# A change to a kernel

A Trainium2 kernel in raw Bass. Each change is traced through the code before it is run; then its result is given, and at the end why.

## The inputs

From the reference program:

~~~python
kernel_name = 'mk_gnn_resnorm_d4_gnn_r32_f0f7fb'
~~~

The reference program's inputs, by name, type and shape:

~~~text
x: float32 [3125, 64]
src: int32 [103125]
dst: int32 [103125]
edge_attr_3: float32 [103125, 3]
edge_attr_32: float32 [103125, 32]
edge_attr_64: float32 [103125, 64]
edge_weight: float32 [103125]
L0_gnn_w_proj: float32 [4, 64, 64]
L0_gnn_radial_score: float32 [4, 64]
L0_gnn_tangential_score: float32 [4, 64]
L0_gnn_radial_distance_scale: float32 []
L0_gnn_w_out: float32 [64, 64]
L1_gnn_w_l: float32 [3, 64, 64]
L1_gnn_b_l: float32 [3, 64]
L1_gnn_w_r: float32 [3, 64, 64]
L1_gnn_gamma: float32 [3, 64]
L1_gnn_beta: float32 [3, 64]
L1_gnn_w_res: float32 [64, 64]
L1_gnn_b_res: float32 [64]
L1_gnn_w_fc: float32 [64, 64]
L1_gnn_b_fc: float32 [64]
L2_gnn_WQ: float32 [64, 64]
L2_gnn_bQ: float32 [64]
L2_gnn_WK: float32 [64, 64]
L2_gnn_bK: float32 [64]
L2_gnn_WV: float32 [64, 64]
L2_gnn_bV: float32 [64]
L2_gnn_WO: float32 [64, 64]
L2_gnn_bO: float32 [64]
L2_gnn_We1: float32 [32, 32]
L2_gnn_be1: float32 [32]
L2_gnn_We2: float32 [32, 8]
L2_gnn_be2: float32 [8]
~~~

## The kernel

This version passes the check below. Parts that the changes do not touch are left out, as marked.

~~~python
import concourse.bass as bass
from concourse import mybir
from contextlib import ExitStack, contextmanager
F32 = mybir.dt.float32
BF16 = mybir.dt.bfloat16
F8 = mybir.dt.float8e4
F16 = mybir.dt.float16
I32 = mybir.dt.int32
ALU = mybir.AluOpType
ACT = mybir.ActivationFunctionType
AX = mybir.AxisListType.X
RMAX = bass.bass_isa.ReduceOp.max
P = 128
N, E, F = 3125, 103125, 64
NW = 25
NP = NW * P
FULLW, RESTW = N // P, N % P
H0, H2, DK = 4, 8, 8
# ... lines 19 to 22 left out
ED = 32
U = 5
TILES = -(-E // P)
TAIL0 = TILES * P - E
G = 3
TURN = 2 * G
TT = TILES + TURN
CH = -(-TT // P)
HW = 2 * NW
Q, QN = 4, 16
KEY = NW * QN
# ... lines 34 to 45 left out
MOST_EXACT = 15.0
# ... lines 47 to 86 left out
class Chain:
    def __init__(self, eng, sem, base=0):
        self.eng, self.sem, self.n, self.base = eng, sem, 0, base
    def __call__(self, ins):
        ins.then_inc(self.sem, 1)
        self.n += 1
        self.eng.wait_ge(self.sem, self.base + self.n)
# ... lines 94 to 97 left out
def node_linear(nc, ph, tag, src, weights, fin, fout, bias, dst, scale=None):
# ... lines 99 to 108 left out
            def _(pool):
                with pool.Fori(0, NW // U) as i:
                    pool.wait_ge(s_turned_ps, i + 1)
                    pool.tensor_copy(staged[:, :, :], src[:, bass.ds(i * U, U), 0:fin]).then_inc(s_staged, 1)
# ... lines 113 to 128 left out
            def _(act):
                act.sem_inc(s_turned, 1)
                act.sem_inc(s_out_ps, 1)
                with act.Fori(0, NW // U) as i:
                    act.wait_ge(s_turned_ps, i + 2)
                    act.wait_ge(s_out_ps, i + 1)
                    act.copy(turned[0:fin, :, :], turned_ps[0:fin, 0:U, :]).then_inc(s_turned, 1)
# ... lines 136 to 166 left out
def build(nc, a, out):
    with Phase(nc, "all") as whole:
# ... lines 169 to 190 left out
        over_most = sb("over_most", [P, 2])
# ... lines 192 to 205 left out
        most = sb("most", [P, H0 * H2])
# ... lines 207 to 225 left out
        def loop_windows(eng, body, before=None, after=None, again=None):
# ... lines 227 to 245 left out
                def _(sp):
                    if there:
                        sp.dma_start(spilled, kept).then_inc(s, 16)
                    else:
                        sp.dma_start(kept, spilled).then_inc(s, 16)
                    sp.wait_ge(s, 16)
            nc.all_engine_barrier()
        def node_iota(ph):
            iota = ph.sb("iota", [P, P])
            starts = ph.sb("starts", [P, NW])
            s = ph.sem("s_iota")
            with nc.Block() as block:
                @block.gpsimd
                def _(pool):
                    pool.iota(iota[:, :], [[1, P]], base=0, channel_multiplier=0,
                              allow_small_or_imprecise_dtypes=True).then_inc(s, 1)
                    pool.iota(starts[:, :], [[P, NW]], base=0, channel_multiplier=0,
                              allow_small_or_imprecise_dtypes=True).then_inc(s, 1)
                    pool.wait_ge(s, 2)
# ... lines 265 to 271 left out
                def _(sp):
                    sp.dma_start(src_i[:, :], src_kept).then_inc(s, 16)
                    sp.dma_start(dst_f[:, :], dst_kept).then_inc(s, 16)
                    sp.wait_ge(s, 32)
            nc.all_engine_barrier()
            return src_i, dst_f
        def edge_sums(ph, tag, table, weights, out, tables, iotas):
            src_i, dst_f = tables
            iota, starts = iotas
# ... lines 281 to 287 left out
            with Phase(nc, tag) as px:
                acc = px.ps("acc", [P, 2 * BANK])
                s_zero, s_used, s_idx, s_seen, s_rows, s_steps, s_ready, s_free = (
                    px.sem(n) for n in ("s_zero", "s_used", "s_idx", "s_seen", "s_rows", "s_steps", "s_ready", "s_free"))
                with nc.Block() as block:
# ... lines 293 to 304 left out
                    def _(dve):
# ... lines 306 to 308 left out
                        def body(w, t, v, end):
# ... lines 310 to 315 left out
                            dve.tensor_scalar(into[:, :], iota[:, :], rel[:, 0:1], None, ALU.is_equal).then_inc(s_steps, 1)
                            if weights is None:
                                dve.tensor_copy(values[:, 0:F], rows[:, :]).then_inc(s_steps, 1)
                            else:
                                of = weights[:, bass.ds(t, 1), :].squeeze(1)
# ... lines 321 to 347 left out
        def subtract_largest(ph, tag, scores, target, dst_f, iotas):
            iota, starts = iotas
# ... lines 350 to 356 left out
            with Phase(nc, tag) as px:
                s_steps, s_low, s_top, s_steps2, s_seen, s_matched = (
                    px.sem(n) for n in ("s_steps", "s_low", "s_top", "s_steps2", "s_seen", "s_matched"))
                def match(dve, w, t, s, n):
# ... lines 361 to 363 left out
                    dve.tensor_scalar(into[:, :], iota[:, :], rel[:, 0:1], None, ALU.is_equal).then_inc(s, 1)
                    dve.wait_ge(s, n + 1)
                with nc.Block() as block:
                    @block.gpsimd
                    def _(pool):
                        def body(w, t, v, end):
                            pool.wait_ge(s_low, v + 1)
                            pool.sem_inc(s_seen, 1)
                            pool.partition_all_reduce(tops[:, :, :].rearrange("p h n -> p (h n)"),
                                                      spread_out[:, :, :].rearrange("p h n -> p (h n)"), P, RMAX).then_inc(s_top, 1)
                        loop_windows(pool, body)
# ... lines 375 to 403 left out
        with Phase(nc, "first") as first:
# ... lines 405 to 409 left out
            with Borrowed(nc, "setup", flat) as ph:
                x_in = ph.sb("x_in", [P, NW, F])
                lens = ph.sb("lens", [P, TT])
                with Borrowed(nc, "strips", flat, ph.at) as pt:
# ... lines 414 to 419 left out
                    ramp_i = pt.sb("ramp_i", [P, HW * Q], I32)
                    strip = pt.sb("strip", [P, 4, HW * Q])
# ... lines 422 to 424 left out
                    touch = [pt.sb(f"touch{n}", [P, CH, HW * Q]) for n in range(3)]
                    reach = pt.sb("reach", [P, 2, HW * Q])
                    reach_all = pt.sb("reach_all", [P, 2, HW * Q])
# ... lines 428 to 433 left out
                    lo_i = pt.sb("lo_i", [P, HW * Q], I32)
# ... lines 435 to 440 left out
                        pt.sem(n) for n in ("s_zero", "s_ld", "s_pool", "s_ch", "s_floats", "s_turned", "s_reach", "s_all",
                                            "s_copied", "s_kept", "s_tables"))
                    def rows_of(ap):
                        return ap.rearrange("p (c i) -> p c i", i=P)
                    with nc.Block() as block:
                        @block.sync
                        def _(sp):
# ... lines 448 to 456 left out
                            with nc.allow_non_contiguous_dma("rows"):
# ... lines 458 to 465 left out
                        def _(pool):
                            step = Chain(pool, s_pool)
                            step(pool.memset(ident[:, :], 0.0))
                            step(pool.affine_select(out=ident[:, :], in_=ident[:, :], compare_op=ALU.not_equal, fill=1.0,
                                                    base=0, pattern=[[-1, P]], channel_multiplier=1))
                            step(pool.iota(ramp_i[:, :], [[QN, HW * Q]], base=0, channel_multiplier=0))
                            step(pool.tensor_copy(strip[:, 0, :], ramp_i[:, :]))
                            step(pool.iota(tile_i[:, :], [[P, CH]], base=1, channel_multiplier=1))
                            step(pool.tensor_copy(tile_f[:, 0, :], tile_i[:, :]))
                            step(pool.iota(sixes_i[:, :], [[TURN, MOST_TURNS]], base=0, channel_multiplier=0))
# ... lines 476 to 480 left out
                        def _(dve):
# ... lines 482 to 498 left out
                            def by_tile(ap):
                                return ap.unsqueeze(1).broadcast_to([P, CH, HW * Q])
                            step(dve.tensor_tensor(touch[0], over(ends[:, 0, :], HW * Q), by_tile(strip[:, 0, :]), ALU.is_ge))
                            step(dve.tensor_tensor(touch[1], over(ends[:, 1, :], HW * Q), by_tile(strip[:, 1, :]), ALU.is_le))
                            step(dve.tensor_tensor(touch[0], touch[0], touch[1], ALU.mult))
                            for n in range(2):
                                step(dve.tensor_tensor(touch[1 + n], touch[0], over(tile_f[:, n, :], HW * Q), ALU.mult))
# ... lines 506 to 523 left out
                            step(dve.tensor_reduce(half[:, 0, :], strip[:, 3, :].rearrange("p (w q) -> p w q", q=Q), AX, ALU.max))
# ... lines 525 to 528 left out
                            step(dve.tensor_reduce(win[:, 0, :], lo.rearrange("p (w q) -> p w q", q=2 * Q), AX, ALU.min))
                            step(dve.tensor_reduce(win[:, 1, :], top.rearrange("p (w q) -> p w q", q=2 * Q), AX, ALU.max))
# ... lines 531 to 547 left out
                            by_strip = lo.rearrange("p (w q) -> p w q", q=Q)
                            step(dve.tensor_tensor(by_strip, by_strip, over(half[:, 1, :], Q), ALU.min))
# ... lines 550 to 559 left out
                            los = lo_i[:, :].rearrange("p (w q) -> p q w", q=Q)
# ... lines 561 to 581 left out
                        def _(pe):
                            pe.wait_ge(s_f, 1)
                            pe.wait_ge(s_pool, 8)
                            for n in range(3):
                                for c in range(CH):
                                    last = nc.tensor.transpose(turn_ps[:, n, c * P:(c + 1) * P], row[:, n, c * P:(c + 1) * P],
                                                               ident[:, :])
                            last.then_inc(s_turned, 1)
                        @block.scalar
                        def _(act):
                            act.wait_ge(s_turned, 1)
                            act.copy(src_i[:, :], turn_ps[:, 0, 0:TT]).then_inc(s_copied, 1)
                            act.copy(dst_f[:, :], turn_ps[:, 1, 0:TT]).then_inc(s_copied, 1)
                            act.copy(lens[:, :], turn_ps[:, 2, 0:TT]).then_inc(s_copied, 1)
# ... lines 596 to 612 left out
                with nc.Block() as block:
                    @block.sync
                    def _(sp):
# ... lines 616 to 619 left out
                        with nc.allow_non_contiguous_dma("rows"):
# ... lines 621 to 624 left out
                    def _(dve):
                        step = Chain(dve, s_ch)
                        dve.wait_ge(s_ld, 96)
                        for n in range(2):
                            step(dve.tensor_tensor(prod[:, :, :], w_proj[:, :, :], score[:, n].rearrange("p (h f) -> p h f", f=F), ALU.mult))
                            step(dve.tensor_reduce(u[:, n * H0:(n + 1) * H0], prod[:, :, :], AX, ALU.add))
                        step(dve.tensor_scalar(neg_c[:, :], neg_c[:, :], -1.0, None, ALU.mult))
                        step(dve.tensor_scalar(lens[:, :], lens[:, :], neg_c[:, 0:1], None, ALU.mult))
                node_linear(nc, lambda nc, tag: Borrowed(nc, tag, flat, ph.at), "l0", x_in, u[:, :], F, A0, None, logits)
                with nc.Block() as block:
                    @block.sync
                    def _(sp):
                        sp.wait_ge(s_less, 1)
                        with nc.allow_non_contiguous_dma("table rows"):
# ... lines 639 to 645 left out
                    def _(pool):
                        pool.wait_ge(s_top, 1)
                        pool.partition_all_reduce(top_all[:, :, :].rearrange("p a n -> p (a n)"),
                                                  top[:, :, :].rearrange("p a n -> p (a n)"), P, RMAX).then_inc(s_all, 1)
# ... lines 650 to 691 left out
            with Phase(nc, "edges0") as ph:
                no_rows = ph.sb("no_rows", [P, P], F16)
                ramp = ph.sb("ramp", [P, KEY], F16)
                places = ph.sb("places", [P, P], BF16)
                nodes = ph.sb("nodes", [P, P])
                strip_key = ph.sb("strip_key", [P, Q])
                idx = ph.sb("idx", [P, 2 * TURN], I32)
                rows = ph.sb("rows", [P, 2 * TURN, ROW0])
                low = ph.sb("low", [P, 2, Q, P], BF16)
                cell = ph.sb("cell", [P, 2, Q, KEY], BF16)
# ... lines 702 to 704 left out
                hidden = ph.sb("hidden", [P, 4, P])
                bias_out = ph.sb("bias_out", [P, 4, 4 * H2])
                most_new = ph.sb("most_new", [P, 4 * H2])
                w1 = ph.sb("w1", [P, P])
                w2 = ph.sb("w2", [P, 4 * H2])
                b1 = ph.sb("b1", [P, 1])
                radial_out = ph.sb("radial_out", [P, ROW0])
                cells_ps = ph.ps("cells_ps", [P, Q, BANK])
# ... lines 713 to 717 left out
                over_bias = ph.sb("over_bias", [P, 1])
                over_now = ph.sb("over_now", [P, 2])
# ... lines 720 to 722 left out
                s_w, s_zero, s_iota, s_strip, s_idx, s_seen, s_fro, s_into, s_half, s_landed = (
                    ph.sem(n) for n in ("s_w", "s_zero", "s_iota", "s_strip", "s_idx", "s_seen", "s_one_hots", "s_into",
                                        "s_half_done", "s_landed"))
                s_attr, s_attr_ps, s_attr_t, s_hid_ps, s_hid, s_bias_ps, s_bias, s_most, s_bias_st = (
                    ph.sem(n) for n in ("s_attr", "s_attr_ps", "s_attr_t", "s_hidden_ps", "s_hidden", "s_bias_ps", "s_bias",
                                        "s_most", "s_bias_stored"))
                s_evac, s_radial, s_radial_st, s_seen_act = (
# ... lines 730 to 766 stand in the diff
                    return bias_kept[first_row, :].rearrange("(s p j) h -> p s (j h)", p=P, j=4)
                with nc.Block() as block:
# ... lines 769 to 774 stand in the diff
                                pool.wait_ge(s_half, 4 * i + g + 1)
                                pool.sem_inc(s_seen, 1)
                                for j in range(G):
                                    n = G * g + j
                                    pool.indirect_dma_start(rows[:, n, :], None, table0,
                                                            bass.IndirectOffsetOnAxis(ap=idx[:, n:n + 1], axis=0)).then_inc(s_rows[g], 16)
                    @block.sync
# ... lines 782 to 787 stand in the diff
                                sp.sem_inc(s_landed, 1)
                    @block.vector
                    def _(dve):
# ... lines 791 to 796 stand in the diff
                            dve.tensor_reduce(tans[:, col, :].squeeze(1), tan_ps[:, 0:3 * TAN].rearrange("p (n c) -> p c n", n=3), AX,
                                              ALU.add).then_inc(s_tan_read, 1)
                        def read_over(n, other):
                            dve.wait_ge(s_over, n + 1)
                            dve.sem_inc(s_seen_dve, 1)
                            dve.tensor_tensor(over_most[:, other:other + 1], over_most[:, other:other + 1], over_now[:, other:other + 1],
                                              ALU.max).then_inc(s_over_read, 1)
                        dve.sem_inc(s_into, 1)
                        with dve.Fori(0, NW) as w:
                            for side in range(2):
                                hw = dve.snap(2 * w + side)
# ... lines 808 to 817 left out
                                if side == 0:
                                    dve.tensor_scalar(nodes[:, :], nodes[:, :], float(P), None, ALU.add).then_inc(s_strip, 1)
                                dve.tensor_scalar(strip_key[:, :], strip_key[:, :], float(Q * KEY), None, ALU.add).then_inc(s_strip, 1)
                                dve.wait_ge(s_strip, 3 * w + 2 + side)
                                dve.sem_inc(s_seen_dve, 1)
                                with dve.Fori(cum, end) as v:
                                    done = dve.snap(v - cum)
                                    here = dve.snap(rlo + TURN * done)
                                    base = least(dve, here, TILES)
# ... lines 827 to 829 left out
                                    tiles = [[in_range(dve.snap(lo[q] + 2 * done + h), 0, TT - 1, "strips stay within the tiles") for q in range(Q)]
                                             for h in range(2)]
                                    at_once(dve, base, base_next, slot_next, *tiles[0], *tiles[1])
                                    for h in range(2):
# ... lines 834 to 838 left out
                                        for q in range(Q):
                                            dve.tensor_scalar(low[:, h, q, :], places[:, :], src_low[:, bass.ds(tile[q], 1)], None, ALU.is_equal)
                                            last = dve.tensor_scalar(cell[:, h, q, :], ramp[:, :], strip_key[:, q:q + 1],
                                                                     key[:, bass.ds(tile[q], 1)], ALU.add, ALU.is_equal)
                                        last.then_inc(s_fro, 1)
                                        for j in range(G):
                                            t = dve.snap(base + h * G + j)
                                            last = dve.tensor_scalar(into_w[:, h, j, :], nodes[:, :], dst_f[:, bass.ds(t, 1)],
                                                                     weight[:, bass.ds(t, 1)], ALU.is_equal, ALU.mult)
                                        last.then_inc(s_into, 1)
                                dve.wait_ge(s_bias, 2 * w + side + 1)
                                dve.tensor_reduce(most_new[:, :], bias_out[:, :, :].rearrange("p s c -> p c s"), AX, ALU.max).then_inc(s_most, 1)
                                dve.wait_ge(s_most, 2 * w + side + 1)
                                dve.tensor_tensor(most[:, :], most[:, :], most_new[:, :], ALU.max).then_inc(s_most_all, 1)
                                read_tan(2 * w + side, bass.ds(hw, 1))
                                read_over(2 * w + side, 1 - side)
                        for n in range(HW, HW + 3):
                            read_tan(n, slice(n, n + 1))
                        read_over(HW, 1)
                        for b in range(3):
                            dve.wait_ge(s_bias, HW + 1 + b)
                            dve.wait_ge(s_most_all, HW + b)
                            dve.tensor_reduce(most_new[:, :], bias_out[:, :, :].rearrange("p s c -> p c s"), AX, ALU.max).then_inc(s_most, 1)
                            dve.wait_ge(s_most, HW + b + 1)
                            dve.tensor_tensor(most[:, :], most[:, :], most_new[:, :], ALU.max).then_inc(s_most_all, 1)
                        dve.wait_ge(s_most_all, HW + 3)
                    @block.tensor
                    def _(pe):
# ... lines 867 to 877 left out
                        def to_hidden(m):
                            pe.wait_ge(s_attr_t, m + 2)
                            pe.wait_ge(s_hid, m + 1)
                            nc.tensor.matmul(hidden_ps[:, :, :], w1[:, :], attr_t[:, :, :], start=True, stop=True).then_inc(s_hid_ps, 1)
                        def to_bias(m):
                            pe.wait_ge(s_hid, m + 1)
                            pe.wait_ge(s_bias, m + 1)
                            for s in range(4):
                                last = nc.tensor.matmul(bias_ps[:, s, 0:4 * H2], hidden[:, s, :], w2[:, :], start=True, stop=True)
                            last.then_inc(s_bias_ps, 1)
                        def tan(n, side, blocks):
                            pe.wait_ge(s_tan_read, n + 1)
                            if side == 0:
                                pe.wait_ge(s_kept, 32 * blocks + 32)
                            pe.sem_inc(s_seen_pe, 1)
                            for c in range(NW):
                                last = nc.tensor.matmul(tan_ps[:, 0:3 * TAN], last_count[:, c, :],
# ... lines 895 to 900 stand in the diff
                                hw = pe.snap(2 * w + side)
                                cum, end = turn_range(pe, bass.ds(hw, 1))
                                turn_attr(2 * w + side)
                                pe.wait_ge(s_evac, 2 * w + side + 1)
                                for q in range(Q):
                                    nc.tensor.matmul(cells_ps[:, q, 0:KEY], no_rows[:, :], ramp[:, :], start=True, stop=True)
                                if side == 0:
                                    pe.wait_ge(s_radial, w + 1)
                                    nc.tensor.matmul(radial_ps[:, 0:ROW0], no_rows[:, :], ramp[:, 0:ROW0], start=True, stop=True)
                                with pe.Fori(cum, end) as v:
                                    slot = pe.snap((v & 1) * TURN)
                                    for h in range(2):
                                        pe.wait_ge(s_fro, 2 * v + h + 1)
                                        for q in range(Q):
                                            nc.tensor.matmul(cells_ps[:, q, 0:KEY], low[:, h, q, :], cell[:, h, q, :], start=False, stop=True,
# ... lines 916 to 920 left out
                                                                    rows[:, bass.ds(slot + h * G + j, 1), :].squeeze(1),
                                                                    start=False, stop=True, skip_group_check=True)
                                        last.then_inc(s_half, 1)
# ... lines 924 to 936 stand in the diff
                        act.sem_inc(s_attr_t, 1)
                        act.sem_inc(s_bias, 1)
                        def load_attr(first_edge):
# ... lines 940 to 943 left out
                        def silu(m):
                            act.wait_ge(s_hid_ps, m + 1)
                            act.wait_ge(s_bias_ps, m + 1)
                            act.activation(hidden[:, :, :], hidden_ps[:, :, :], ACT.Silu, bias=b1[:, 0:1]).then_inc(s_hid, 1)
                        def keep_bias(m, first_row):
                            act.wait_ge(s_bias_ps, m + 1)
                            act.wait_ge(s_most, m + 1)
                            act.wait_ge(s_bias_st, 16 * m + 16)
                            act.copy(bias_out[:, :, :], bias_ps[:, :, 0:4 * H2]).then_inc(s_bias, 1)
# ... lines 953 to 958 stand in the diff
                        act.sem_inc(s_over, 1)
                        with act.Fori(0, NW) as w:
                            for side in range(2):
                                hw = act.snap(2 * w + side)
                                cum, end = turn_range(act, bass.ds(hw, 1))
                                keep_attr(2 * w + side)
                                load_attr(bass.ds(least(act, act.snap((hw + 1) * BATCH), E - BATCH), BATCH))
                                act.wait_ge(s_half, 2 * end + 4)
                                if side == 0:
                                    act.wait_ge(s_kept, 32 * w + 32)
                                act.sem_inc(s_seen_fp8, 1)
                                mine = this_count[:, :, side * HALF:(side + 1) * HALF]
                                act.copy(mine.rearrange("p c (q d) -> p q c d", d=QN),
                                         cells_ps[:, :, 0:KEY].rearrange("p q (c d) -> p q c d", d=QN), saturate=True).then_inc(s_evac, 1)
                                if side == 1:
# ... lines 974 to 977 left out
                                silu(2 * w + side)
                                keep_bias(2 * w + side, bass.ds(hw * BATCH, BATCH))
                                act.wait_ge(s_evac, 2 * w + side + 2)
                                act.wait_ge(s_over_read, 2 * w + side + 1)
                                act.sem_inc(s_seen_fp8, 1)
                                act.activation(over_by[:, :, :], mine, ACT.Relu, bias=over_bias[:, 0:1],
                                               accum_out=over_now[:, side:side + 1]).then_inc(s_over, 1)
                                if side == 1:
# ... lines 986 to 991 left out
                        keep_bias(HW, slice(HW * BATCH, HW * BATCH + BATCH))
                        keep_bias(HW + 1, slice(BATCH + E - BATCH, BATCH + E))
                        act.wait_ge(s_bias_st, 16 * (HW + 3))
                        act.dma_start(bias_kept[BATCH + (TILES - 1) * P:BATCH + TILES * P, :].rearrange("(p j) h -> p (j h)", j=4),
                                      bias_out[3 * P // 4:P, 3, :]).then_inc(s_bias_st, 16)
# ... lines 997 to 1016 left out
        with Phase(nc, "heads") as first:
            mean = first.sb("mean", [P, NW, F])
            w_out = first.sb("w_out", [F, F])
            with Phase(nc, "heads0") as ph:
# ... lines 1021 to 1039 left out
                s_ld, s_w, s_zero, s_ch, s_msg, s_mps, s_msg_t, s_mean, s_mean_sb, s_clean, s_tps, s_y_t, s_lin, s_xn, s_var, s_rstd = (
# ... lines 1041 to 1046 left out
                def blocks(g):
                    return slice(g * U, (g + 1) * U)
                with nc.Block() as block:
                    @block.sync
                    def _(sp):
                        with nc.allow_non_contiguous_dma("rows"):
                            sp.dma_start(x[:, 0:FULLW, :], by_node(a["x"][0:FULLW * P])).then_inc(s_ld, 16)
                            for g in range(GR):
# ... lines 1055 to 1058 left out
                                if g == 0:
# ... lines 1060 to 1062 left out
                                    sp.dma_start(w_heads[:, :, :], wh).then_inc(s_w, 16)
                                    sp.dma_start(w_out[:, :], a["L0_gnn_w_out"]).then_inc(s_w, 16)
                    @block.gpsimd
                    def _(pool):
                        pool.memset(minus_half[:, :], -0.5).then_inc(s_init, 1)
                        pool.tensor_copy(ident16[:, :], ident[:, :]).then_inc(s_init, 1)
                        pool.wait_ge(s_init, 2)
                        pool.wait_ge(s_deg, 1)
                        pool.partition_all_reduce(deg_top[:, 1:2], deg_top[:, 0:1], P, RMAX).then_inc(s_deg_all, 1)
                        for g in range(GR):
                            rstd_group(pool, st, g, s_var, s_rstd)
# ... lines 1074 to 1096 left out
                    def _(pe):
# ... lines 1098 to 1104 left out
                        def means(g):
# ... lines 1106 to 1108 left out
                            else:
                                pe.wait_ge(s_w, 32)
# ... lines 1111 to 1137 left out
                    def _(dve):
                        step = Chain(dve, s_ch)
                        dve.memset(x[:, NW - 1, :], 0.0).then_inc(s_zero, 1)
                        dve.tensor_reduce(deg_top[:, 0:1], over_most[:, :], AX, ALU.max).then_inc(s_deg, 1)
# ... lines 1142 to 1197 left out
            def exact_first_layer():
                with Borrowed(nc, "exact0", flat) as ph:
# ... lines 1200 to 1214 left out
                    with nc.Block() as block:
                        @block.sync
                        def _(sp):
                            sp.wait_ge(s_zero, 1)
                            with nc.allow_non_contiguous_dma("single edges"):
# ... lines 1220 to 1254 left out
                    with nc.Block() as block:
                        @block.vector
                        def _(dve):
                            dve.tensor_scalar(score[:, :, :], score[:, :, :], 0.0, None, ALU.min).then_inc(s_neg, 1)
                        @block.scalar
                        def _(act):
                            act.wait_ge(s_neg, 1)
                            act.activation(score[:, :, :], score[:, :, :], ACT.Exp).then_inc(s_exp, 1)
                    edge_sums(ph, "sums0", a["x"], score, sums, tables, iotas)
                    with nc.Block() as block:
                        @block.vector
                        def _(dve):
# ... lines 1267 to 1271 left out
                            for k in range(A0):
                                part = sums[:, :, k * F:(k + 1) * F]
                                step(dve.tensor_tensor(part, part, over(den[:, :, k], F), ALU.mult))
# ... lines 1275 to 1278 left out
                            for k in range(H0):
                                part = sums[:, :, k * F:(k + 1) * F]
                                step(dve.tensor_tensor(part, part, twice[:, :, :], ALU.subtract))
# ... lines 1282 to 1284 left out
                    with nc.Block() as block:
                        @block.vector
                        def _(dve):
                            dve.tensor_tensor(mean[:, :, :], mean[:, :, :], part_mean[:, :, :], ALU.add).then_inc(s_ch3, 1)
                            dve.wait_ge(s_ch3, 1)
                    nc.all_engine_barrier()
                    counts_to_dram(ph, False)
            with nc.If(nc.values_load(flags[0:1, 0:1], min_val=0, max_val=1) > 0):
                nc.all_engine_barrier()
                with Phase(nc, "again") as ph:
                    s_zero, s_ld = ph.sem("s_zero"), ph.sem("s_ld")
                    with nc.Block() as block:
                        @block.vector
                        def _(dve):
                            dve.memset(x[:, NW - 1, :], 0.0).then_inc(s_zero, 1)
                        @block.sync
                        def _(sp):
                            sp.wait_ge(s_zero, 1)
                            with nc.allow_non_contiguous_dma("rows"):
                                sp.dma_start(x[:, 0:FULLW, :], by_node(a["x"][0:FULLW * P])).then_inc(s_ld, 16)
                                sp.dma_start(x[0:RESTW, FULLW, :], a["x"][FULLW * P:N]).then_inc(s_ld, 16)
                            sp.wait_ge(s_ld, 32)
                exact_first_layer()
                nc.all_engine_barrier()
                with Borrowed(nc, "nodes0", flat, COUNTS) as ph:
# ... lines 1310 to 1312 left out
                    with nc.Block() as block:
                        @block.vector
                        def _(dve):
                            step = Chain(dve, s_ch2)
                            step(dve.tensor_tensor(tmp[:, :, :], mean[:, :, :], mean[:, :, :], ALU.is_equal))
                            step(dve.memset(y[:, :, :], 0.0))
                            step(dve.copy_predicated(y[:, :, :], tmp[:, :, :].bitcast(I32), mean[:, :, :]))
                            step(dve.tensor_scalar(mean[:, :, :], y[:, :, :], 3.4028234e38, -3.4028234e38, ALU.min, ALU.max))
                    node_linear(nc, lambda nc, tag: Borrowed(nc, tag, flat, ph.at), "out0", mean, w_out[:, :], F, F, None, y)
                    norm = Norm(ph, "norm", stat, minus_half)
                    with nc.Block() as block:
                        @block.gpsimd
                        def _(pool):
                            norm.on_gpsimd(pool)
                        @block.vector
                        def _(dve):
                            step = Chain(dve, s_ch3)
                            step(dve.scalar_tensor_tensor(y[:, :, :], x[:, :, :], 2.0, y[:, :, :], ALU.mult, ALU.add))
                            norm.on_vector(step, dve, y[:, :, :], x[:, :, :], tmp[:, :, :])
# ... lines 1332 to 1334 left out
        def sum_over_edges(tag, h, dst, start):
            with Borrowed(nc, tag, flat, start) as ph:
                tables, iotas = edge_tables(ph), node_iota(ph)
                s_st = ph.sem("s_st")
                with nc.Block() as block:
                    @block.sync
                    def _(sp):
                        with nc.allow_non_contiguous_dma("table rows"):
                            sp.dma_start(by_node(table_h), h).then_inc(s_st, 16)
                        sp.wait_ge(s_st, 16)
# ... lines 1345 to 1347 left out
        def wipe_counts(ph):
            s_wiped = ph.sem("s_wiped")
            with nc.Block() as block:
                @block.vector
                def _(dve):
                    dve.memset(flat[:, :], 0.0).then_inc(s_wiped, 1)
                    dve.wait_ge(s_wiped, 1)
# ... lines 1355 to 1372 left out
        def slow_rounds(q3, norms):
            with Borrowed(nc, "slow", flat) as ph:
# ... lines 1375 to 1383 left out
                part = ph.sb("part", [P, NW, F])
# ... lines 1385 to 1401 left out
                    def _(dve):
                        step = Chain(dve, s_ch)
                        dve.wait_ge(s_ld, 16 * 16)
                        step(dve.tensor_scalar(inv_deg[:, :], deg[:, :], 1.0, None, ALU.max))
                        step(dve.reciprocal(inv_deg[:, :], inv_deg[:, :]))
                        step(dve.tensor_scalar(stat[:, 0, :], deg[:, :], 1.0, None, ALU.min))
                        step(dve.tensor_tensor(inv_deg[:, :], inv_deg[:, :], stat[:, 0, :], ALU.mult))
                        step(dve.tensor_copy(h_in, x[:, :, :]))
# ... lines 1410 to 1414 left out
                        def _(dve):
                            step = Chain(dve, s_ch)
                            step(dve.tensor_tensor(cat[:, :, 0:F], cat[:, :, 0:F], over(inv_deg[:, :], F), ALU.mult))
# ... lines 1418 to 1422 left out
                        def _(pool):
                            norm.on_gpsimd(pool)
                        @block.vector
                        def _(dve):
                            def each(n):
                                return vecs[:, n, :].unsqueeze(1).broadcast_to([P, NW, F])
                            step = Chain(dve, s_ch)
                            norm.on_vector(step, dve, y[:, :, :], y[:, :, :], tmp[:, :, :])
                            step(dve.tensor_tensor(y[:, :, :], y[:, :, :], each(3 + r), ALU.mult))
                            step(dve.tensor_tensor(y[:, :, :], y[:, :, :], each(6 + r), ALU.add))
                            step(dve.tensor_scalar(y[:, :, :], y[:, :, :], 0.0, None, ALU.max))
# ... lines 1434 to 1440 left out
                        def _(dve):
                            step = Chain(dve, s_ch)
                            step(dve.tensor_tensor(h_in, y[:, :, :], residual, ALU.add))
# ... lines 1444 to 1448 left out
                    def _(pool):
                        norm.on_gpsimd(pool)
                    @block.vector
                    def _(dve):
                        step = Chain(dve, s_ch)
                        step(dve.tensor_tensor(y[:, :, :], y[:, :, :], x[:, :, :], ALU.add))
                        norm.on_vector(step, dve, y[:, :, :], x[:, :, :], tmp[:, :, :])
# ... lines 1456 to 1461 left out
                    def _(sp):
                        with nc.allow_non_contiguous_dma("table rows"):
                            sp.dma_start(by_node(table_kv), kv[:, :, :]).then_inc(s_st, 16)
                            sp.wait_ge(s_q, 1)
                            sp.dma_start(by_node(table_q), y[:, :, :]).then_inc(s_st, 16)
                        sp.wait_ge(s_st, 32)
# ... lines 1468 to 1478 left out
        with Phase(nc, "attention") as layer:
# ... lines 1480 to 1583 left out
                    def _(pool):
                        pool.memset(q3[:, NW, :, :], 0.0).then_inc(s_init, 1)
                        pool.memset(half[:, :], 0.5).then_inc(s_init, 1)
                        for e in range(LR + GR):
                            rstd_group(pool, st, e, s_var, s_rstd)
# ... lines 1589 to 1739 left out
                    def _(pool):
                        pool.wait_ge(s_top, 1)
                        pool.partition_all_reduce(top_all[:, :], top[:, :], P, RMAX).then_inc(s_all, 1)
                        pool.wait_ge(s_bound, 1)
                        pool.tensor_tensor(bound[:, :], bound[:, :], half[:, :], ALU.pow).then_inc(s_root, 1)
# ... lines 1745 to 1757 left out
            def attend(tag, clamped):
                with Phase(nc, tag) as ph:
# ... lines 1760 to 1762 left out
                    nodes = ph.sb("nodes", [P, P])
# ... lines 1764 to 1792 left out
                    with nc.Block() as block:
                        @block.gpsimd
                        def _(pool):
                            pool.iota(nodes[:, :], [[1, P]], base=0, channel_multiplier=0,
                                      allow_small_or_imprecise_dtypes=True).then_inc(s_init, 1)
                            pool.iota(starts[:, :], [[P, NW + 1]], base=0, channel_multiplier=0,
                                      allow_small_or_imprecise_dtypes=True).then_inc(s_init, 1)
# ... lines 1800 to 1810 left out
                        def _(sp):
                            sp.dma_start(src_i[:, :], src_kept).then_inc(s_ld, 16)
                            sp.dma_start(dst_f[:, :], dst_kept).then_inc(s_ld, 16)
                            with sp.Fori(0, NW) as w:
                                cum, end, hw = of_window(sp, w)
                                rlo = sp.snap(load_word(sp, 2, bass.ds(hw, 1)) >> TILE_BIT)
                                with sp.Fori(cum, end) as v:
                                    for g in range(4):
                                        if g % 2 == 0:
                                            base = least(sp, sp.snap(rlo + 2 * TURN * (v - cum) + g * G), TILES)
# ... lines 1821 to 1835 left out
                        def _(dve):
# ... lines 1837 to 1841 left out
                            def next_idx(base, g):
                                dve.tensor_copy(idx[:, g * G:(g + 1) * G], src_i[:, bass.ds(base + (g % 2) * G, G)]).then_inc(s_idx, 1)
# ... lines 1844 to 2038 left out
                        def _(dve):
                            dve.memset(lift[:, :], 0.0).then_inc(s_zero, 1)
                        @block.sync
                        def _(sp):
                            with nc.allow_non_contiguous_dma("rows"):
                                for t0 in range(0, TT, TT // 4):
                                    sp.dma_start(bias_kept[BATCH + t0 * P:BATCH + (t0 + TT // 4) * P, :].rearrange("(t p) h -> p t h", p=P),
                                                 bias[:, t0:t0 + TT // 4, :]).then_inc(s_new, 16)
                            sp.wait_ge(s_new, 64)
# ... lines 2048 to 2056 left out
                    def _(pool):
                        pool.wait_ge(s_low, 1)
                        pool.partition_all_reduce(low[:, 1:2], low[:, 0:1], P, RMAX).then_inc(s_all, 1)
                    @block.vector
                    def _(dve):
                        step = Chain(dve, s_ch)
                        step(dve.tensor_scalar(seen[:, :, :], attn[:, :, F:F + H2], SMALLEST, None, ALU.is_lt))
                        step(dve.tensor_tensor(seen[:, :, :], seen[:, :, :], over(deg[:, :], H2), ALU.mult))
                        dve.tensor_reduce(low[:, 0:1], seen[:, :, :].rearrange("p w h -> p (w h)"), AX, ALU.max).then_inc(s_low, 1)
                        dve.wait_ge(s_all, 1)
                        step(dve.tensor_scalar(low[:, 2:3], low[:, 1:2], 0.0, None, ALU.is_gt))
                        step(dve.tensor_copy(flags[:, 2:3], low[:, 2:3]))
# ... lines 2069 to 2075 left out
            with Phase(nc, "last") as ph:
# ... lines 2077 to 2097 left out
                with nc.Block() as block:
# ... lines 2099 to 2113 left out
                    def _(act):
                        for g in range(GR):
                            act.wait_ge(s_tps, g + 1)
                            if g:
                                act.wait_ge(s_lin, g)
                            act.copy(turned[0:F, :, :], turned_ps[0:F, 0:U, :]).then_inc(s_turned, 1)
# ... lines 2120 to 2162 left out
                    def _(dve):
                        step = Chain(dve, s_ch)
                        def shares(g):
                            bs = slice(g * U, (g + 1) * U)
                            part = attn[:, bs, 0:F].rearrange("p u (h d) -> p u h d", d=DK)
                            step(dve.tensor_scalar(rden[:, :, :], attn[:, bs, F:F + H2], TINY, None, ALU.max))
                            step(dve.reciprocal(rden[:, :, :], rden[:, :, :]))
                            dve.tensor_tensor(part, part, rden[:, :, :].unsqueeze(3).broadcast_to([P, U, H2, DK]), ALU.mult).then_inc(s_attn, 1)
# ... lines 2171 to 2208 left out
                            def _(pool):
                                norm.on_gpsimd(pool)
                            @block.vector
                            def _(dve):
                                step = Chain(dve, s_ch2)
                                step(dve.tensor_tensor(total[:, :, :], total[:, :, :], extra[:, :, :], ALU.add))
                                norm.on_vector(step, dve, total[:, :, :], total[:, :, :], square[:, :, :])
                                dve.sem_inc(s_res, 1)
                            @block.sync
                            def _(sp):
                                sp.wait_ge(s_res, 1)
                                with nc.allow_non_contiguous_dma("rows"):
                                    sp.dma_start(by_node(out[0:FULLW * P]), total[:, 0:FULLW, :]).then_inc(s_again, 16)
                                    sp.dma_start(out[FULLW * P:N], total[0:RESTW, FULLW, :]).then_inc(s_again, 16)
                                sp.wait_ge(s_again, 32)
# ... lines 2224 to 2244 left out
~~~

## The check

Each version is built for the chip and then run in the instruction-level simulator with its race detector on. The run must end, and the outputs must be finite and agree with the reference within bounds. A version can fail by a data race, a semaphore race, a deadlock, NaN or inf, wrong values, a read of memory that it has not written, or a refusal by the build. The simulator fills memory that was never written with NaN and refuses most reads of bytes that still belong to an earlier tile.

## Change 1, to the kernel above

~~~diff
--- before.py
+++ after.py
@@ -730,37 +730,6 @@
                     ph.sem(n) for n in ("s_cells_read", "s_radial_read", "s_radial_stored", "s_seen_act"))
                 s_seen_dve, s_most_all = ph.sem("s_seen_dve"), ph.sem("s_most_all")
                 s_rows = [ph.sem(f"s_rows{g}") for g in range(4)]
-                with nc.Block() as block:
-                    @block.gpsimd
-                    def _(pool):
-                        pool.memset(w1[:, :], 0.0).then_inc(s_zero, 1)
-                        pool.memset(w2[:, :], 0.0).then_inc(s_zero, 1)
-                        pool.memset(hidden[:, :, :], 0.0).then_inc(s_zero, 1)
-                        pool.memset(bias_out[:, :, :], 0.0).then_inc(s_zero, 1)
-                        pool.memset(most[:, :], 0.0).then_inc(s_zero, 1)
-                        pool.memset(no_rows[:, :], 0.0).then_inc(s_zero, 1)
-                        pool.iota(ramp[:, :], [[1, KEY]], base=0, channel_multiplier=0,
-                                  allow_small_or_imprecise_dtypes=True).then_inc(s_zero, 1)
-                        pool.iota(places[:, :], [[1, P]], base=0, channel_multiplier=0,
-                                  allow_small_or_imprecise_dtypes=True).then_inc(s_zero, 1)
-                        pool.iota(nodes[:, :], [[1, P]], base=-P, channel_multiplier=0,
-                                  allow_small_or_imprecise_dtypes=True).then_inc(s_zero, 1)
-                        pool.iota(strip_key[:, :], [[KEY, Q]], base=-Q * KEY, channel_multiplier=0,
-                                  allow_small_or_imprecise_dtypes=True).then_inc(s_zero, 1)
-                        pool.memset(over_bias[:, :], -MOST_EXACT).then_inc(s_zero, 1)
-                        pool.memset(over_now[:, :], 0.0).then_inc(s_zero, 1)
-                        pool.memset(over_most[:, :], 0.0).then_inc(s_zero, 1)
-                        pool.wait_ge(s_zero, 13)
-                    @block.sync
-                    def _(sp):
-                        sp.wait_ge(s_zero, 2)
-                        with nc.allow_non_contiguous_dma("weights"):
-                            for k in range(4):
-                                part = slice(k * ED, (k + 1) * ED)
-                                sp.dma_start(w1[part, part], a["L2_gnn_We1"]).then_inc(s_w, 16)
-                                sp.dma_start(w2[part, k * H2:(k + 1) * H2], a["L2_gnn_We2"]).then_inc(s_w, 16)
-                                sp.dma_start(b1[part, :], a["L2_gnn_be1"].rearrange("(f a) -> f a", a=1)).then_inc(s_w, 16)
-                        sp.wait_ge(s_w, 16 * 12)
                 def attr_rows(first_edge):
                     return a["edge_attr_32"][first_edge, :].rearrange("(s p j) f -> p s (j f)", p=P, j=4)
                 def bias_rows(first_row):
@@ -769,6 +738,14 @@
                     @block.gpsimd
                     def _(pool):
                         pairs = in_range(load_word(pool, 0, slice(HW, HW + 1)), 1, NW * TILES, "half of all turns")
+                        pool.iota(places[:, :], [[1, P]], base=0, channel_multiplier=0,
+                                  allow_small_or_imprecise_dtypes=True).then_inc(s_iota, 1)
+                        pool.iota(ramp[:, :], [[1, KEY]], base=0, channel_multiplier=0,
+                                  allow_small_or_imprecise_dtypes=True).then_inc(s_iota, 1)
+                        pool.iota(strip_key[:, :], [[KEY, Q]], base=-Q * KEY, channel_multiplier=0,
+                                  allow_small_or_imprecise_dtypes=True).then_inc(s_iota, 1)
+                        pool.iota(nodes[:, :], [[1, P]], base=-P, channel_multiplier=0,
+                                  allow_small_or_imprecise_dtypes=True).then_inc(s_iota, 1)
                         with pool.Fori(0, pairs) as i:
                             for g in range(4):
                                 pool.wait_ge(s_idx, 4 * i + g + 1)
@@ -782,6 +759,13 @@
                     def _(sp):
                         pairs = in_range(load_word(sp, 0, slice(HW, HW + 1)), 1, NW * TILES, "half of all turns")
                         sp.sem_inc(s_landed, 4)
+                        sp.wait_ge(s_zero, 2)
+                        with nc.allow_non_contiguous_dma("weights"):
+                            for k in range(4):
+                                part = slice(k * ED, (k + 1) * ED)
+                                sp.dma_start(w1[part, part], a["L2_gnn_We1"]).then_inc(s_w, 16)
+                                sp.dma_start(w2[part, k * H2:(k + 1) * H2], a["L2_gnn_We2"]).then_inc(s_w, 16)
+                                sp.dma_start(b1[part, :], a["L2_gnn_be1"].rearrange("(f a) -> f a", a=1)).then_inc(s_w, 16)
                         with sp.Fori(0, pairs) as i:
                             for g in range(4):
                                 sp.wait_ge(s_rows[g], 16 * G * i + 16 * G)
@@ -791,6 +775,11 @@
                         first_base = in_range(dve.snap(load_word(dve, 2, slice(0, 1)) >> TILE_BIT), 0, TILES, "first tile")
                         for h in range(2):
                             dve.tensor_copy(idx[:, h * G:(h + 1) * G], src_i[:, bass.ds(first_base + h * G, G)]).then_inc(s_idx, 1)
+                        for of in (w1[:, :], w2[:, :], no_rows[:, :], over_now[:, :], over_most[:, :], hidden[:, :, :], bias_out[:, :, :], most[:, :]):
+                            dve.memset(of, 0.0).then_inc(s_zero, 1)
+                        dve.memset(over_bias[:, :], -MOST_EXACT).then_inc(s_zero, 1)
+                        dve.wait_ge(s_zero, 9)
+                        dve.wait_ge(s_iota, 4)
                         def read_tan(n, col):
                             dve.wait_ge(s_tan, n + 1)
                             dve.sem_inc(s_seen_dve, 1)
@@ -895,6 +884,9 @@
                                                         parts0[:, side * NW + c, :, :].rearrange("p k f -> p (k f)"),
                                                         start=(c == 0), stop=(c == NW - 1))
                             last.then_inc(s_tan, 1)
+                        pe.wait_ge(s_zero, 9)
+                        pe.wait_ge(s_iota, 4)
+                        pe.wait_ge(s_w, 16 * 12)
                         nc.tensor.matmul(tan_ps[:, 0:3 * TAN], no_rows[:, :], ramp[:, 0:3 * TAN], start=True, stop=True).then_inc(s_tan, 1)
                         with pe.Fori(0, NW) as w:
                             for side in range(2):
@@ -924,13 +916,13 @@
                                 to_hidden(2 * w + side)
                                 to_bias(2 * w + side)
                                 tan(2 * w + side, side, w)
-                        for side in range(2):
-                            tan(HW + side, side, NW)
                         turn_attr(HW)
                         to_hidden(HW)
                         to_bias(HW)
+                        tan(HW, 0, NW)
                         pe.wait_ge(s_bias, HW + 2)
                         to_bias(HW + 1)
+                        tan(HW + 1, 1, NW)
                     @block.scalar
                     def _(act):
                         act.preload_act_table(ACT.Silu)
@@ -953,6 +945,8 @@
                             act.wait_ge(s_bias, m + 2)
                             act.dma_start(bias_rows(first_row), bias_out[:, :, :]).then_inc(s_bias_st, 16)
                         load_attr(slice(0, BATCH))
+                        act.wait_ge(s_zero, 9)
+                        act.wait_ge(s_w, 16 * 12)
                         act.sem_inc(s_bias_st, 16)
                         act.sem_inc(s_radial_st, 16)
                         act.sem_inc(s_kept, 32)
~~~

### Trace

1. Hunks in order.
 - Hunk 1 deletes the set-up Block. It held pool memsets and iotas on `s_zero` (13), the weight DMAs on `s_w` (192), and the pool and SP end waits.
 - Hunk 2 puts four iotas on the pool queue with `s_iota`: `places`, `ramp`, `strip_key`, `nodes`.
 - Hunk 3 puts the 12 weight DMAs on SP after `wait_ge(s_zero, 2)`.
 - Hunk 4 puts nine memsets on DVE with `s_zero`, then waits for `s_zero` 9 and `s_iota` 4.
 - Hunk 5 adds PE waits for `s_zero` 9, `s_iota` 4 and `s_w` 192.
 - Hunk 6 reorders the PE tail: `tan(HW)` goes after `to_bias(HW)`, and `tan(HW + 1)` goes after `wait_ge(s_bias, HW + 2)` and `to_bias(HW + 1)`. It concerns `tan_ps`, `bias_ps`, `s_tan`, `s_bias`.
 - Hunk 7 adds ACT waits for `s_zero` 9 and `s_w` 192 after the first `load_attr`.

2. Are all thirteen initialised buffers still initialised? The old list is w1, w2, hidden, bias_out, most, no_rows, ramp, places, nodes, strip_key, over_bias, over_now, over_most. The DVE tuple has w1, w2, no_rows, over_now, over_most, hidden, bias_out, most (8), plus `over_bias` (1). The pool has the other 4. The total is 13, with shapes, bases and values unchanged. `s_zero` reaches 9 and `s_iota` reaches 4, matching the waits. `s_iota` is declared with the other semaphores; whether an unprinted line uses it is not visible.

3. Can `wait_ge(s_zero, 2)` on SP pass before w1 and w2 are cleared? Every printed increment of `s_zero` comes from DVE, and the first two memsets are of w1 and w2. The Trainium skill describes the VectorE queue as strict FIFO, so the first two increments belong to those two memsets. The weight DMAs then overwrite cleared bytes. b1 has no memset, but its four slices of 32 rows fill 128 partitions. Closed by the order of the tuple.

4. Who reads the weights? `to_hidden` reads w1 and `to_bias` reads w2, both on PE after `wait_ge(s_w, 16 * 12)`. `silu` reads b1 on ACT after the same wait. Three DMAs per k over k = 0..3 make 12, and 12 × 16 = 192 is the full total, so no partial count can satisfy the wait. This closes.

5. Who reads the iotas and cleared tiles?
 - DVE adds to `nodes` and `strip_key` and reads `places` and `ramp` only after `s_iota` 4.
 - PE's first matmul reads `no_rows` and `ramp` after its own waits.
 - ACT reads `over_bias` and writes `over_now`, `hidden` and `bias_out` after `s_zero` 9.
 - DVE's own reads of `bias_out`, `most` and `over_most` follow `wait_ge(s_zero, 9)`.
 The pool iotas are followed by indirect DMAs reading `idx`, a different tile, guarded by `s_idx`.

6. Does the start deadlock? DVE issues the `idx` copies and memsets with no printed wait in front, then waits for the pool iotas, which follow only a `load_word`. SP waits for two DVE memsets. PE waits for DVE, pool and SP, and ACT for DVE and SP. There is no edge back into DVE or pool, so the start runs through.

7. Now the tail, with HW = 50. First the value of `s_tan`. PE's opening matmul gives 1. `tan(n)` adds one each for n = 0..49, giving 51 after the loop. DVE in the loop runs `read_tan(0)` to `read_tan(49)`; the last waits for `s_tan` 50. `s_tan_read` is then 50.

8. The value of `s_bias` and `s_most`. ACT opens with `act.sem_inc(s_bias, 1)`. `keep_bias(m)` waits for `s_most` m+1, then its copy adds one to `s_bias`. At m = 0, DVE waits for `s_bias` 1, reduces the zeroed `bias_out`, and brings `s_most` to 1. `keep_bias(0)` then passes and `s_bias` is 2. In the middle, m = 25: DVE waits for `s_bias` 26 and brings `s_most` to 26, then `keep_bias(25)` raises `s_bias` to 27. At m = 49, `s_most` becomes 50 and `s_bias` becomes 51. After the loops, `s_most` = 50, `s_bias` = 51, `s_tan` = 51.

9. Could an unprinted line give `s_most` an extra unit? DVE's `wait_ge(s_most, 2 * w + side + 1)` directly follows its own reduce and has to cover exactly that reduce before `most_new` is read. The tail's `wait_ge(s_most, HW + b + 1)` has the same form. The waits thus count only the DVE reduces. ACT's opening increments are printed or in the diff, and none is to `s_most`.

10. PE tail by hand in the new order.
 - `turn_attr(50)`, `to_hidden(50)` and `to_bias(50)` come first. `to_bias(50)` waits for `s_bias` 51, which is met, and raises `s_bias_ps`.
 - `tan(50, 0, NW)` waits for `s_tan_read` 51. DVE's `read_tan(50)` needs `s_tan` 51, which is there, so it supplies that. `tan(50)` raises `s_tan` to 52.
 - `pe.wait_ge(s_bias, HW + 2)` needs 52. It stands in front of both `to_bias(51)` and `tan(51, 1, NW)`.

11. Who gives `s_bias` 52? Only `keep_bias(HW, ...)`, on ACT. Before its copy it executes `act.wait_ge(s_most, m + 1)`, which is `s_most` 51. That count is produced by DVE's tail loop at b = 0, after `dve.wait_ge(s_bias, HW + 1 + b)` (51, met).

12. Where is DVE before b = 0? `for n in range(HW, HW + 3): read_tan(n, ...)` comes first in its program, then `read_over(HW, 1)`, then the b loop.
 - `read_tan(50)` waits for 51: passes.
 - `read_tan(51)` waits for 52: passes after `tan(50)`.
 - `read_tan(52)` waits for `s_tan` 53, which only `tan(51)` supplies.

 The diff leaves this DVE tail alone.

13. The cycle is closed. DVE at `read_tan(52)` waits for PE's `tan(51)`. PE stands at `wait_ge(s_bias, 52)` and waits for ACT's `keep_bias(50)`. ACT stands at `wait_ge(s_most, 51)` and waits for DVE's b = 0 reduce, behind `read_tan(52)`. Each wait blocks its own engine's stream, so nothing later can slip past.

14. Did the old order avoid it? Both tans came first: `tan(50)` gave 52 and `tan(51)` gave 53, with no `s_bias` wait above HW between them. DVE got through all three reads to b = 0, `s_most` reached 51, `keep_bias(50)` raised `s_bias` to 52, and PE passed. The counts agree with passing code; only the placement of the last tan breaks.

15. Ranking. The start-up moves close in steps 2 to 6, with `s_iota`'s possible hidden use unresolved. The tail cycle is independent of schedule and data, since it lies in straight-line code after the loops with fixed counts. The forecast is a deadlock among DVE, PE and ACT at the end of the `edges0` block.

Verdict before the run: it deadlocks (chance of passing: 2 in 100).

### Result

The version deadlocked.

~~~text
DeadlockException: Deadlock detected!
simulate(): machine quiescent with 5 timeline(s) still parked — deadlock:
  Core 0: DVE waits for PE, PE waits for ACT, ACT waits for DVE.
  The program has branches, so an instruction said to be still to come may never run.
  Core 0: DVE is stuck at I-1385 (EventSemaphore, just before kernel.py:786): edges0_s_tan (Sem102) is 52 and must be >= 53. PE I-1833 (Matmult, kernel.py:883) would add 1, but comes 30 instructions after I-1802, where PE is stuck.
  Core 0: PE is stuck at I-1802 (EventSemaphore, just before kernel.py:875): edges0_s_bias (Sem123) is 51 and must be >= 52. ACT I-2011 (TensorCopy, kernel.py:944) would add 1, but comes 1 instruction after I-2010, where ACT is stuck; 1 more instruction would add to it.
  Core 0: ACT is stuck at I-2010 (EventSemaphore, just before kernel.py:944): edges0_s_most (Sem124) is 50 and must be >= 51. DVE I-1392 (TensorReduce, kernel.py:850) would add 1, but comes 5 instructions after I-1385, where DVE is stuck; 2 more instructions would add to it.
  Core 0: PL is stuck at I-2039 (EventSemaphore, just before kernel.py:58): barrier_Pool_Activation_PE_DVE_SP_gather (Sem96) is 1 and must be >= 4. ACT I-2030 (Drain, just after kernel.py:989) would add 1, but comes 9 instructions after I-2010, where ACT is stuck; 562 more instructions would add to it.
  ... the rest is left out
~~~

## Trying a fix

Step 13 closes this cycle. DVE's 52 against 53 on edges0_s_tan is read_tan(52), PE's 51 against 52 on edges0_s_bias is the wait before tan(HW + 1, 1, NW), and ACT's 50 against 51 on edges0_s_most is keep_bias(HW). The message's remainder is cut.

~~~diff
--- before.py
+++ after.py
@@ -921,7 +921,7 @@
                         to_bias(HW)
                         tan(HW, 0, NW)
+                        tan(HW + 1, 1, NW)
                         pe.wait_ge(s_bias, HW + 2)
                         to_bias(HW + 1)
-                        tan(HW + 1, 1, NW)
                     @block.scalar
                     def _(act):
~~~

With tan(51) ahead of the s_bias wait, s_tan reaches 53 after s_tan_read 52. DVE then reaches b = 0, s_most becomes 51, keep_bias(50) gives s_bias 52, and PE reaches to_bias(51). The start-up moves and the early to_bias(50) stay. No count or allocation changes. The remaining risk is a race or a bad value in later code that the deadlock hid; the printed waits order the moved initialisation. Chance of passing: 92 in 100.

The patched version passed the check.

The run bears out the cause: with `tan(HW + 1, 1, NW)` ahead of `pe.wait_ge(s_bias, HW + 2)` the block ends and the whole check passes; the patched version was not run on a chip. The patch cures the fault. It gives up one part of the change, the last `tan` behind `to_bias(HW + 1)`, and keeps `to_bias(HW)` ahead of both calls. No run tested the start-up hunks alone.

## Why change 1 failed

The deciding rule comes from the code: an engine must not wait for a count whose producer in turn needs something that the engine issues only behind that wait. Before the change both tail `tan` calls stood ahead of PE's `s_bias` wait.

A chip would likely hang too (not run), since the Trainium skill's "Debugging Trainium Hangs" lists an unsatisfiable set of semaphore waits as a cause.

The trace in hindsight. The forecast was right, and steps 10 to 13 decided it. Step 9 inferred, with some ACT lines unprinted, that `s_most` has no extra unit; the count in the message confirms it. The result also settles that the moved start-up code did not block the run before the tail. The possible other use of `s_iota` left open in steps 2 and 15 stopped neither run, and the patched version keeps that start-up code and passes.

To carry over. When a call is moved behind a wait in an engine's stream, follow that wait's producer through the other engines, and check that none of them first waits for the moved call, here DVE's three reads taken ahead of its reduce.
